# A change to a kernel

A Trainium2 kernel in raw Bass. Each change is traced through the code before it is run; then its result is given, and at the end why.

## The inputs

From the reference program:

~~~python
kernel_name = 'mk_seq_preln_d1_jaxref_r4_48d2ce'
~~~

The reference program's inputs, by name, type and shape:

~~~text
L0_attn_x: float32 [4, 2048, 256]
L0_attn_ln_w: float32 [256]
L0_attn_ln_b: float32 [256]
L0_attn_W_in: float32 [256, 1024]
L0_attn_conv_w: float32 [512, 1, 4]
L0_attn_conv_b: float32 [512]
L0_attn_W_xproj: float32 [512, 144]
L0_attn_W_dt: float32 [16, 512]
L0_attn_b_dt: float32 [512]
L0_attn_A_log: float32 [512, 64]
L0_attn_D: float32 [512]
L0_attn_W_out: float32 [512, 256]
L0_ffn_w_gate: int32 [768, 256]
L0_ffn_w_up: int32 [768, 256]
L0_ffn_w_down: int32 [256, 768]
~~~

## The kernel

This version passes the check below. Parts that the changes do not touch are left out, as marked.

~~~python
from contextlib import ExitStack
import concourse.bass as bass
from concourse import mybir
ALU = mybir.AluOpType
ACT = mybir.ActivationFunctionType
F32 = mybir.dt.float32
BF16 = mybir.dt.bfloat16
I32 = mybir.dt.int32
P = 128
BATCH, SEQ, DM = 4, 2048, 256
DI, NS, RANK, TAPS = 512, 64, 16, 4
HID = 768
TOK = BATCH * SEQ
EPS = 1e-5
WSCALE = 1.0 / 127.0
TW = 512
NT = TOK // TW
TPB = SEQ // TW
SUB = TW // P
KD = DM // P
MI = DI // P
MH = HID // P
N_TURNS = 3 * KD * MH
T = 32
NF = TOK // T
HALVES, ROWS, SLOTS = 2, 8, 16
PAIRS = DI // 2
TH = T // 2
# ... lines 29 to 31 left out
GROUPS = 8
LEAD = 5
GP = 2
PARTS, PLACES = 3, 5
COMBOS = [(i, j) for i in range(PARTS) for j in range(PARTS) if i + j < 4]
NCB = len(COMBOS)
COPIES = (2, 2, 1, 1)
WSTEPS = 4
# ... lines 40 to 42 left out
NG = DI // P
# ... lines 44 to 51 left out
def norm_stage(nc, d, xnT):
    with ExitStack() as ctx:
# ... lines 54 to 100 left out
        def over_pairs(eng, pair):
            with eng.Fori(0, NT // 4) as jj:
# ... lines 103 to 107 left out
        def _(sp):
# ... lines 109 to 113 left out
            for w, name in enumerate(("w_gate", "w_up")):
# ... lines 115 to 120 left out
            places = [(c, h, half) for c in range(NCB) for h in range(2) for half in range(HALVES)]
            for i in range(NT):
# ... lines 123 to 130 left out
                here = places[(i - 3) * len(places) // (NT - 3):(i - 2) * len(places) // (NT - 3)]
                for c, h, half in here:
                    dst = bass.AP(image, (c * 2 + h) * row + half * SLOTS * P + h * NS,
                                  [[SLOTS * row, ROWS], [P, SLOTS], [1, NS]])
                    at = h * PAIRS + half * P
                    src = d["a_parts"][COMBOS[c][0], at:at + P, :]
                    sp.dma_start(dst, src.rearrange("(s k) n -> k s n", k=ROWS)).then_inc(placed, 16)
            sp.wait_ge(placed, 16 * len(places))
        @block.vector
        def _(dve):
            def layernorm(j, s, k, src):
                for g in range(SUB):
                    nc.vector.bn_stats(stats[:, s, k, g, :], src[:, g, :]).then_inc(stats_done, 1)
# ... lines 144 to 162 left out
            a_steps(nc.vector.tensor_tensor(a[:, :, :], a[:, :, :], a_split[:, 0], ALU.subtract))
            a_steps(nc.vector.tensor_copy(a_split[:, 1], a[:, :, :]))
            a_steps(nc.vector.tensor_tensor(a_split[:, 2], a[:, :, :], a_split[:, 1], ALU.subtract))
# ... lines 166 to 182 left out
        def _(pool):
# ... lines 184 to 189 left out
            pool.sem_inc(res_done, 4)
# ... lines 191 to 203 left out
        def _(pe):
            pe.wait_ge(w_cast, 2)
            for n in range(N_TURNS):
                if n % 4 == 0 and n >= 8:
                    pe.wait_ge(w_read, n // 4 - 1)
                w, at = turned_from(n)
                last = nc.tensor.transpose(turn_bank[:, n // 4 % 2, n % 4 * P:(n % 4 + 1) * P], w_bf[:, w, at:at + P],
# ... lines 211 to 214 left out
            pe.sem_inc(tr_done, 2)
            with pe.Fori(0, NT // 2) as j:
# ... lines 217 to 225 left out
        def _(act):
            act.sem_inc(tr_read, 4)
            act.sem_inc(res_stored[0], 16)
            act.sem_inc(res_stored[1], 16)
# ... lines 230 to 237 left out
            for q in range(N_TURNS // 4):
                act.wait_ge(w_turned, q + 1)
                nc.scalar.activation(w_t[:, q * 4 * P:(q + 1) * 4 * P], turn_bank[:, q % 2, 0:4 * P], ACT.Identity
# ... lines 241 to 244 left out
            def scaled(j, s, k, src, dst, done):
                act.wait_ge(shift_done, j * 4 + k * 2 + s + 1)
                for g in range(SUB):
                    nc.scalar.activation(dst[:, g, :], src[:, g, :], ACT.Identity, bias=shift[:, s, k, g:g + 1],
                                         scale=rstd[:, s, k, g:g + 1]).then_inc(done, 1)
            def turned_out(j, s):
                act.wait_ge(tr_done, j * 2 + s + 3)
                for k in range(KD):
                    nc.scalar.activation(xnT[:, k, bass.ds((j * 2 + s) * TW, TW)], tr[:, s, k, :], ACT.Identity,
# ... lines 254 to 266 left out
            for s in range(2):
                act.wait_ge(res_stored[s], 16 * (NT // 2 + 1))
            act.wait_ge(w_t_stored, 16)
def project_stage(nc, d, xnT):
    with ExitStack() as ctx:
# ... lines 272 to 275 left out
        w_in = sb("p_w_in", [P, KD, 2 * DI])
        w_x = sb("p_w_x", [P, MI, RANK + 4 * NS])
        w_dt = sb("p_w_dt", [RANK, DI])
# ... lines 279 to 289 left out
        b_turn = sb("p_b_turn", [P, SUB, NCB, NS], BF16)
        c_out = sb("p_c_out", [P, TW])
        u_turn = sb("p_u_turn", [P, PARTS, SUB, DI])
# ... lines 293 to 295 left out
        w1 = sb("p_w1", [P, MI, TW])
        lw = sb("p_lw", [P, MI, TW])
        du = sb("p_du", [P, MI, TW])
        dparts = sb("p_dparts", [P, 3, MI, TW], BF16)
        uparts = sb("p_uparts", [P, 3, MI, TW], BF16)
# ... lines 301 to 318 left out
        delta_done = sem("delta_done")
        du_done = sem("du_done")
        d1_done, dr_done, d2_done = sem("d1_done"), sem("dr_done"), sem("d2_done")
        d3_done = sem("d3_done")
        u1_done, ur_done, u2_done = sem("u1_done"), sem("ur_done"), sem("u2_done")
        u3_done = sem("u3_done")
        b1_done, br_done, b2_done, b3_done = sem("b1_done"), sem("br_done"), sem("b2_done"), sem("b3_done")
        ident_ready = sem("ident_ready")
        cleared = sem("cleared")
        turned = sem("turned")
# ... lines 329 to 332 left out
        dparts_stored = sem("dparts_stored")
# ... lines 334 to 336 left out
        def over_tiles(eng, step):
            def batch(b, last):
                for c in range(TPB):
                    def at(c):
                        if c < TPB:
                            return b * TPB + c, c, b
                        return None if last else ((b + 1) * TPB + (c - TPB), c - TPB, b + 1)
                    step(b * TPB + c, c, b, at(c + 1), at(c + 2))
            with eng.Fori(0, BATCH - 1) as b:
                batch(b, False)
            batch(BATCH - 1, True)
        @block.sync
        def _(sp):
            wx = d["W_xproj"].rearrange("(m p) n -> p m n", p=P)
            sp.dma_start(w_in[:, :, :], d["W_in"].rearrange("(k p) n -> p k n", p=P)).then_inc(weights, 16)
            sp.dma_start(w_x[:, :, 0:RANK], wx[:, :, 0:RANK]).then_inc(weights, 16)
            for r in range(4):
                at, frm = RANK + NS * r, RANK + NS * (r // 2)
                sp.dma_start(w_x[:, :, at:at + NS], wx[:, :, frm:frm + NS]).then_inc(weights, 16)
            sp.dma_start(w_dt[:, :], d["W_dt"]).then_inc(weights, 16)
            sp.dma_start(conv_w[:, :, :], d["conv_w"].rearrange("(m p) o k -> p m (o k)", p=P)).then_inc(weights, 16)
            sp.dma_start(conv_b[:, :], d["conv_b"].rearrange("(m p) -> p m", p=P),
                         allow_slow_non_contiguous=True).then_inc(weights, 16)
            sp.dma_start(b_dt[:, :], d["b_dt"].rearrange("(m p) -> p m", p=P),
                         allow_slow_non_contiguous=True).then_inc(weights, 16)
            def tile_of(dram, i):
                return dram.rearrange("(m p) t -> p m t", p=P)[:, :, bass.ds(i * TW, TW)]
            def front_stores(i, c, b):
                sp.wait_ge(in_read, i * 8 + 10)
                sp.dma_start(tile_of(d["sz"], i), sz[:, :, :]).then_inc(sz_stored, 16)
                sp.wait_ge(u_ready, i * 4 + 8)
# ... lines 368 to 374 stand in the diff
                for part in range(3):
                    sp.wait_ge(turn_read, i * 11 + 13 + 2 * part)
                    for k, (_, j) in enumerate(COMBOS):
                        if j == part and k < PLACES:
                            sp.dma_start(d["u_rows"][rows, k, :].rearrange("(s p) q -> p s q", p=P),
                                         u_turn[:, j, :, :].bitcast(BF16)).then_inc(turns_stored[j], 16)
                sp.wait_ge(turn_read, i * 11 + 22)
                sp.dma_start(d["b_rows"][rows].rearrange("(s p) c n -> p s c n", p=P),
                             b_turn[:, :, :, :]).then_inc(turns_stored[3], 16)
                if not last_one:
                    sp.dma_start(d["C"][:, rows], c_out[:, :]).then_inc(c_stored, 16)
            def step(i, c, b, ahead1, ahead2):
                turn_stores(i)
                if ahead1:
                    front_stores(*ahead1)
                back_stores(i, c, b)
            front_stores(0, 0, 0)
            sp.wait_ge(cleared, 4)
            over_tiles(sp, step)
            turn_stores(NT)
            back_stores(NT, 0, BATCH)
            turn_stores(NT + 1, True)
# ... lines 397 to 403 stand in the diff
        @block.tensor
        def _(pe):
            pe.wait_ge(weights, 16 * n_weights)
            def front(i, m):
                pe.wait_ge(in_read, i * 8 + m + 1)
                for k in range(KD):
                    last = nc.tensor.matmul(in_bank[:, m % 2, :], w_in[:, k, m * P:(m + 1) * P],
                                            xnT[:, k, bass.ds(i * TW, TW)], start=(k == 0), stop=(k == KD - 1))
                last.then_inc(in_ready, 1)
            def back(i, c, b):
                def rows(bank, lo, n):
                    for m in range(MI):
                        last = nc.tensor.matmul(bk_bank[0:n, bank, :], w_x[:, m, lo:lo + n], u[:, c % 2, m, :],
                                                start=(m == 0), stop=(m == MI - 1))
                    last.then_inc(back_ready, 1)
                pe.wait_ge(u_ready, i * 4 + 8)
                pe.wait_ge(back_read, i * 7 + 7)
                rows(2, 0, RANK)
                for m in range(MI):
                    pe.wait_ge(back_read, i * 7 + (8, 8, 9, 10)[m])
                    nc.tensor.matmul(bk_bank[:, (3, 2)[m % 2], :], w_dt[:, m * P:(m + 1) * P], dtr[:, :],
                                     start=True, stop=True).then_inc(back_ready, 1)
                rows(0, RANK, 2 * NS)
                rows(1, RANK + 2 * NS, 2 * NS)
            def turn(i, g):
                if g == 0:
                    pe.wait_ge(u3_done, i + 1)
                    pe.wait_ge(b3_done, i + 1)
                pe.wait_ge(turn_read, i * 11 + (9, 11, 12, 13, 14, 15, 16, 17)[g])
                for n in range(8 if g < 7 else 4):
                    if g < 6:
                        at = (2 * (g % 2) + n // 4) * P
                        src = uparts[:, g // 2, n % 4, at:at + P]
                    else:
                        src = b_parts[:, 2 * (g - 6) + n // 4, n % 4 * P:(n % 4 + 1) * P]
                    last = nc.tensor.transpose(turn_bank[:, g % 2, n * P:(n + 1) * P], src, ident[:, :])
                last.then_inc(turned, 1)
            def step(i, c, b, ahead1, ahead2):
                for m in range(8):
                    if ahead1:
                        front(ahead1[0], m)
                    turn(i, m)
                back(i, c, b)
            pe.wait_ge(ident_ready, 2)
            pe.wait_ge(cleared, 2)
            for m in range(8):
                front(0, m)
            over_tiles(pe, step)
            for i in (NT, NT + 1):
                for g in range(8):
                    turn(i, g)
        @block.scalar
        def _(act):
            act.sem_inc(in_read, 2)
            act.sem_inc(back_read, 7)
            act.sem_inc(u_ready, 4)
            for s in range(2):
                act.sem_inc(u_stored[s], 16)
            act.sem_inc(sz_stored, 16)
            for j in range(4):
                act.sem_inc(turns_stored[j], 16 * COPIES[j])
            act.sem_inc(turn_read, 11)
            act.wait_ge(weights, 16 * n_weights)
            def front(i, m):
                if m == 0:
                    act.wait_ge(xi_free, i + 1)
                if m == MI:
                    act.wait_ge(sz_stored, i * 16 + 16)
                act.wait_ge(in_ready, i * 8 + m + 1)
                if m < MI:
                    nc.scalar.activation(xi[:, m, TAPS - 1:TAPS - 1 + TW], in_bank[:, m % 2, :],
# ... lines 475 to 480 stand in the diff
                for m in range(MI):
                    act.wait_ge(conv_done, i * 4 + m + 1)
                    nc.scalar.activation(u[:, c % 2, m, :], acc[:, m, :], ACT.Silu,
                                         bias=conv_b[:, m:m + 1]).then_inc(u_ready, 1)
            def step(i, c, b, ahead1, ahead2):
                for m in range(8):
                    if ahead1:
                        front(ahead1[0], m)
                    take_turn(i, m)
                if ahead1:
                    middle(*ahead1)
                act.wait_ge(back_ready, i * 7 + 1)
                nc.scalar.activation(dtr[:, :], bk_bank[0:RANK, 2, :], ACT.Identity).then_inc(back_read, 1)
                act.wait_ge(delta_done, i + 1)
                for m in range(MI):
# ... lines 496 to 503 stand in the diff
                nc.scalar.activation(lw[:, :, :], w1[:, :, :], ACT.Ln).then_inc(ln_done, 1)
                act.wait_ge(back_ready, i * 7 + 6)
                act.wait_ge(br_done, i + 1)
                nc.scalar.activation(b_in[:, :], bk_bank[:, 0, :], ACT.Identity).then_inc(back_read, 1)
                act.wait_ge(c_stored, i * 16 + 16)
                act.wait_ge(back_ready, i * 7 + 7)
                nc.scalar.activation(c_out[:, :], bk_bank[:, 1, :], ACT.Identity).then_inc(back_read, 1)
            def take_turn(i, g):
                if g % 2 == 0:
                    each = 16 * COPIES[g // 2]
                    act.wait_ge(turns_stored[g // 2], i * each + each)
                act.wait_ge(turned, i * 8 + g + 1)
                if g < 6:
                    s = 2 * (g % 2)
                    nc.scalar.activation(u_turn[:, g // 2, s:s + 2, :].rearrange("p s q -> p (s q)"),
                                         turn_bank[:, g % 2, :], ACT.Identity).then_inc(turn_read, 1)
                else:
                    n, places = ((2, (0, 1, 2)), (1, (6, 7)))[g - 6]
                    for at in places:
# ... lines 523 to 528 stand in the diff
            over_tiles(act, step)
# ... lines 530 to 538 stand in the diff
            nc.vector.memset(c_out[:, :], 0.0).then_inc(cleared, 1)
            nc.vector.memset(xi[:, :, 0:TAPS - 1], 0.0).then_inc(xi_free, 1)
            dve.wait_ge(weights, 16 * n_weights)
            def front(i, c, b):
                dve.wait_ge(xi_free, i + 1)
                for k in range(TAPS):
                    for m in range(MI):
                        tap, wk = xi[:, m, k:k + TW], conv_w[:, m, k:k + 1]
                        if k == 0:
                            dve.wait_ge(in_read, i * 8 + 3 + m)
                            dve.wait_ge(u_ready, i * 4 + m + 1)
                            nc.vector.tensor_scalar(acc[:, m, :], tap, wk, None, ALU.mult).then_inc(conv_step, 1)
                        else:
                            dve.wait_ge(conv_step, i * 12 + (k - 1) * 4 + m + 1)
                            nc.vector.scalar_tensor_tensor(
                                out=acc[:, m, :], in0=tap, scalar=wk, in1=acc[:, m, :], op0=ALU.mult,
                                op1=ALU.add).then_inc(conv_step if k < TAPS - 1 else conv_done, 1)
                dve.wait_ge(conv_done, i * 4 + 4)
                if c + 1 < TPB:
                    nc.vector.tensor_copy(xi[:, :, 0:TAPS - 1], xi[:, :, TW:TW + TAPS - 1]).then_inc(xi_free, 1)
                else:
                    nc.vector.memset(xi[:, :, 0:TAPS - 1], 0.0).then_inc(xi_free, 1)
            def softplus(i, c):
                dve.wait_ge(exp_done, i + 1)
                dve.wait_ge(d3_done, i + 1)
                nc.vector.tensor_scalar(w1[:, :, :], ex[:, :, :], 1.0, None, ALU.add).then_inc(w1_done, 1)
                dve.wait_ge(w1_done, i + 1)
                nc.vector.scalar_tensor_tensor(out=ex[:, :, :], in0=w1[:, :, :], scalar=1.0, in1=ex[:, :, :],
                                               op0=ALU.subtract, op1=ALU.subtract).then_inc(tail_done, 1)
                dve.wait_ge(tail_done, i + 1)
                dve.wait_ge(ln_done, i + 1)
                nc.vector.tensor_tensor(lw[:, :, :], lw[:, :, :], ex[:, :, :], ALU.subtract).then_inc(log_done, 1)
                dve.wait_ge(log_done, i + 1)
                nc.vector.scalar_tensor_tensor(out=lw[:, :, :], in0=v[:, :, :], scalar=0.0, in1=lw[:, :, :],
                                               op0=ALU.max, op1=ALU.add).then_inc(delta_done, 1)
                dve.wait_ge(u3_done, i + 2)
# ... lines 575 to 593 stand in the diff
                dve.wait_ge(b3_done, i + 2)
                nc.vector.tensor_copy(b_parts[:, 0], b_in[:, :]).then_inc(b1_done, 1)
                dve.wait_ge(b1_done, i + 1)
                nc.vector.tensor_tensor(b_rest[:, :], b_in[:, :], b_parts[:, 0], ALU.subtract).then_inc(br_done, 1)
                dve.wait_ge(br_done, i + 2)
# ... lines 599 to 610 stand in the diff
            dve.wait_ge(in_ready, NT * 8)
            nc.vector.memset(xnT[:, :, :], 0.0)
        @block.gpsimd
        def _(pool):
            pool.sem_inc(u3_done, 2)
            pool.sem_inc(d3_done, 1)
            pool.sem_inc(br_done, 1)
            pool.sem_inc(b3_done, 2)
            pool.sem_inc(du_done, 2)
            nc.gpsimd.memset(ident[:, :], 0.0).then_inc(ident_ready, 1)
            pool.wait_ge(ident_ready, 1)
            nc.gpsimd.affine_select(out=ident[:, :], in_=ident[:, :], compare_op=ALU.not_equal, fill=1.0, base=0,
                                    pattern=[[-1, P]], channel_multiplier=1).then_inc(ident_ready, 1)
def scan_stage(nc, d, xnT):
    with ExitStack() as ctx:
        def sb(name, shape, dt=F32):
            return ctx.enter_context(nc.sbuf_tensor(name, shape, dt))
        def sem(name):
            return ctx.enter_context(nc.semaphore(name))
        H = sb("s_h", [P, 2, PAIRS, TH])
        decay = sb("s_decay", [P, 3, BLOCKS, PT, TH])
        carry = sb("s_carry", [P, CPS, PT])
        first = sb("s_first", [P, 2, PAIRS])
        seed = sb("s_seed", [P, CPS, PT])
        none = sb("s_none", [P, PT])
        x1 = xnT[:, :, :].rearrange("p k t -> p (k t)").bitcast(BF16)
        x1 = x1.rearrange("p (g r f j t) -> p g r f j t", g=2, r=ROWS, f=HALVES, j=SLOTS)
        x2 = sb("s_x2", [P, 2, 4, 4, PAIRS, 2], BF16)
        w2 = sb("s_w2", [P, 2, 8, P], BF16)
        Cs = sb("s_c", [P, 2, 2 * T])
        window = sb("s_window", [P, 2, T * WIN])
        a_w = sb("s_a", [P, HALVES, SLOTS, P], BF16)
        yout = sb("s_y", [P, 2, 2, PAIRS])
        a_bank = ctx.enter_context(nc.psum_tensor("s_abank", [P, 2, GP, ROWS, T], F32))
# ... lines 645 to 647 left out
        rows_loaded = [sem("rows_loaded0"), sem("rows_loaded1")]
# ... lines 649 to 665 left out
        def over_chunks(eng, chunk):
            with eng.Fori(0, NF // 4) as it:
                for c in range(4):
                    chunk(it, it * 4 + c, c)
        def over_chunks_peeled(eng, chunk):
            with eng.Fori(0, NF // 4 - 1) as it:
                for c in range(4):
                    chunk(it, it * 4 + c, c)
            for c in range(4):
                chunk(NF // 4 - 1, NF - 4 + c, c, c == 3)
        @block.sync
        def _(sp):
            sp.dma_start(a_w[:, :, :, :].rearrange("p f j m -> p (f j m)"), d["a_image"]).then_inc(a_loaded, 16)
            deltas = d["delta_rows"].rearrange("c (h f j r) t -> r (c h) f j t", h=2, f=HALVES, r=ROWS)
            us = d["u_rows"].rearrange("(b r) c (h q) -> r (c h) b q", r=8, h=2)
            def widened(r, lo, f):
                src = us[r, 2 * lo:2 * lo + 8, bass.ds(f * 4 + 2 * TW // 8, 4), :]
                return src if r % 2 else bass.AP(src.tensor, src.offset + 1, src.ap)
            bs = d["b_rows"].rearrange("(b r) c n -> (r c) b n", r=8)
            def store_y(f, s, taken):
                sp.wait_ge(y_cleared, 1)
                sp.wait_ge(y_read, taken)
                to = d["y"][bass.ds(f * T + (Y_PAD - 3 * T), T), :]
                to = to.rearrange("(x a t) (h q) -> a (t h) x q", x=2, a=4, h=2)
                for ct in range(4):
                    sp.dma_start(to[ct], yout[32 * ct:32 * ct + WIN, s, :, :]).then_inc(y_stored[s], 16)
            def chunk(it, f, c):
                g = c // 2
                if c % 2 == 0:
# ... lines 695 to 702 stand in the diff
                    sp.wait_ge(w2_cleared, 1)
                    for h in range(2):
                        sp.dma_start(w2[h:P:2, g, :, h * NS:(h + 1) * NS],
                                     bs[:, bass.ds(f * 4 + 2 * TW // 8, 8), :]).then_inc(rows_loaded[g], 16)
                sp.wait_ge(x2_cleared, c % 2 + 1)
                for r in range(8):
                    for lo in range(2):
                        at = 16 * r + 8 * lo
                        sp.dma_start(x2[at:at + 8, c % 2, r // 2].rearrange("p e q t -> p e (q t)"),
                                     widened(r, lo, f)).then_inc(u_loaded[c % 2], 16)
                store_y(f, c % 2, f * 2 + 1)
            over_chunks(sp, chunk)
            for f in range(NF, NF + 3):
                store_y(f, f % 2, min(2 * f + 1, 2 * NF + 4))
            for s in range(2):
                sp.wait_ge(y_stored[s], 64 * (NF // 2 + 2 - s))
        @block.tensor
        def _(pe):
            pe.sem_inc(u_ready, 16)
            pe.sem_inc(a_ready, 64)
            pe.wait_ge(y_read, 2)
            pe.sem_inc(y_ready, 1)
            pe.wait_ge(a_loaded, 16)
            def contract(f, s, x, parts):
                if 0 in parts:
                    pe.wait_ge(scan_done, f * TILES + 4 * x + 8)
                    pe.wait_ge(window_ready, f * 2 + 2 * x + 6)
                    pe.wait_ge(y_read, f * 2 + x + 3)
                of, at = (s, 0) if x else (1 - s, TH)
                for tt in parts:
                    for ct in range(4):
                        t = ct * WSTEPS + tt
                        last = nc.tensor.matmul(y_bank[32 * ct:32 * ct + WIN, 1 - x, :],
                                                window[:, of, (at + t) * WIN:(at + t + 1) * WIN], H[:, 1 - x, :, t],
                                                start=(tt == 0), stop=(tt == WSTEPS - 1))
                if WSTEPS - 1 in parts:
                    last.then_inc(y_ready, 1)
# ... lines 740 to 746 stand in the diff
                        j = j0 + GP * b + jj
                        last = nc.tensor.matmul(a_bank[:, b, jj], a_w[:, half, j, :],
                                                x1[:, g, :, half, j, s * T:(s + 1) * T], start=True, stop=True)
                    last.then_inc(a_ready, 1)
            def firsts(it, f, c, x):
                g, s = c // 2, c % 2
                if x == 0:
                    pe.wait_ge(u_loaded[s], it * 512 + g * 256 + 256)
                pe.wait_ge(first_read, f * 2 + x + 1)
                nc.tensor.matmul(first_bank[:, :, :], w2[:, g, 4 * s + 2 * x, :], x2[:, s, 0, 2 * x],
                                 start=True, stop=True).then_inc(first_ready, 1)
            def chunk(it, f, c, last_one=False):
                s, g = c % 2, c // 2
                for k in range(TILES):
                    n, x, p = f * TILES + k, k // BLOCKS, k % BLOCKS
                    if k == 0:
                        firsts(it, f, c, 1)
                    if k == 4 and not last_one:
                        firsts(it + (c + 1) // 4, f + 1, (c + 1) % 4, 0)
                    pe.wait_ge(scan_done, n + 7)
                    for b in range(2):
                        q = PT * p + 32 * b
                        for e in range(2):
                            dst = u_bank[:, k % 2, 32 * b:32 * b + 32, 8 * e:8 * e + 8]
                            last = nc.tensor.matmul(dst.rearrange("p q (a t) -> p a q t", t=2), w2[:, g, 4 * s + 2 * x + e, :],
                                                    x2[:, s, :, 2 * x + e, q:q + 32, :], start=True, stop=True)
                    last.then_inc(u_ready, 1)
                    if k + LEAD < GROUPS:
                        logits(it, f, c, k + LEAD)
                    elif not last_one:
                        logits(it + (c + 1) // 4, f + 1, (c + 1) % 4, k + LEAD - GROUPS)
# ... lines 778 to 785 left out
        def _(act):
            act.sem_inc(exp_done, 2)
            act.sem_inc(first_read, 1)
            def take_y(f, s, x):
# ... lines 790 to 792 left out
                nc.scalar.activation(yout[:, s, x, :], y_bank[:, x, :], ACT.Identity).then_inc(y_read, 1)
            def exps(f, c, kk):
                n, p, at = f * GROUPS + kk, kk // 2, 32 * (kk % 2)
                step = 1 + c % 2
                act.wait_ge(scan_done, f * TILES + 1 + p)
                for b in range(2):
                    act.wait_ge(a_ready, n * 2 + b + 65)
                    dst = decay[:, 0:step + 1:step, p, at + 16 * b:at + 16 * b + 16, :]
# ... lines 801 to 803 left out
            def firsts(f, x):
                act.wait_ge(first_ready, f * 2 + x + 1)
                nc.scalar.activation(first[:, x, :], first_bank[:, :, 0], ACT.Identity).then_inc(first_read, 1)
            def chunk(it, f, c, last_one=False):
                for k in range(TILES):
# ... lines 809 to 811 left out
                    nc.scalar.activation(u_bank[:, k % 2, :, 0], seed[:, k % CPS, :], ACT.Identity).then_inc(seeded, 1)
# ... lines 813 to 823 left out
                exps(0, 0, kk)
            firsts(0, 0)
            over_chunks_peeled(act, chunk)
            for x in range(2):
                take_y(NF, NF % 2, x)
        @block.vector
        def _(dve):
            nc.vector.memset(window[:, :, :], 0.0).then_inc(window_ready, 6)
            nc.vector.memset(yout[:, :, :, :], 0.0).then_inc(y_cleared, 1)
            nc.vector.memset(y_bank[:, :, :], 0.0).then_inc(y_read, 2)
            nc.vector.memset(w2[:, :, :, :], 0.0).then_inc(w2_cleared, 1)
            for s in range(2):
                nc.vector.memset(x2[:, s], 0.0).then_inc(x2_cleared, 1)
            def chunk(it, f, c):
                for k in range(TILES):
                    n, x, p = f * TILES + k, k // BLOCKS, k % BLOCKS
                    if p == 0:
                        dve.wait_ge(y_ready, f * 2 + x + 1)
                    dve.wait_ge(carried, n * 3 + 3)
                    dve.wait_ge(seeded, n + 1)
                    nc.vector.tensor_tensor_scan(
                        H[:, x, PT * p:PT * p + PT, :].rearrange("p q t -> p (q t)"),
                        decay[:, x * (1 + c % 2), p].rearrange("p q t -> p (q t)"),
                        u_bank[:, k % 2].rearrange("p q t -> p (q t)"), 0.0,
                        ALU.mult, ALU.add).then_inc(scan_done, 1)
            over_chunks(dve, chunk)
        @block.gpsimd
        def _(pool):
            nc.gpsimd.memset(H[:, 1], 0.0).then_inc(scan_done, 8)
            nc.gpsimd.memset(none[:, :], 0.0).then_inc(none_ready, 1)
# ... lines 854 to 860 stand in the diff
                    w = window[NS * h:NS * h + NS, s, :]
                    dst = bass.AP(w.tensor, w.offset + h, [list(w.ap[0]), [WSTEPS * WIN, T // WSTEPS], [WIN + 2, WSTEPS]])
                    at = slice(NS * h, NS * h + NS)
                    src = Cs[at, g, s * T:(s + 1) * T].rearrange("p (a c) -> p a c", c=WSTEPS)
                    nc.gpsimd.tensor_tensor(dst, src, none[at, 0:T].rearrange("p (a c) -> p a c", c=WSTEPS),
                                            ALU.add).then_inc(window_ready, 1)
                    pool.wait_ge(window_ready, f * 2 + 7 + h)
            def chunk(it, f, c, fresh=False):
                s = c % 2
                for k in range(TILES):
                    n, x, p = f * TILES + k, k // BLOCKS, k % BLOCKS
                    before = none[:, :] if fresh and x == 0 else H[:, 1 - x, PT * p:PT * p + PT, TH - 1]
                    decays = decay[:, x * (1 + s), p, :, 0]
                    pool.wait_ge(exp_done, f * 16 + 4 * p + 6)
                    pool.wait_ge(scan_done, n + 5)
                    nc.gpsimd.tensor_tensor(carry[:, k % CPS, :], decays, before, ALU.mult).then_inc(carried, 1)
                    if p == 0:
                        pool.wait_ge(first_read, f * 2 + x + 2)
                    pool.wait_ge(carried, n * 3 + 1)
                    nc.gpsimd.tensor_tensor(seed[:, k % CPS, :], carry[:, k % CPS, :],
                                            first[:, x, PT * p:PT * p + PT], ALU.add).then_inc(carried, 1)
                    nc.gpsimd.tensor_tensor(decays, none[:, :], none[:, :], ALU.mult).then_inc(carried, 1)
                    if k == 1:
                        lay_window(it, f, c, n)
            per = NF // 4 // BATCH
            with pool.Fori(0, BATCH) as b:
                for c in range(4):
                    chunk(b * per, b * (4 * per) + c, c, fresh=c == 0)
                with pool.Fori(1, per) as i:
                    for c in range(4):
                        chunk(b * per + i, (b * per + i) * 4 + c, c)
def output_stage(nc, d):
    with ExitStack() as ctx:
# ... lines 894 to 905 left out
        y = sb("o_y", [P, SUB, DI])
# ... lines 907 to 910 left out
        x1 = sb("o_x1", [P, 2, SUB, DM])
# ... lines 912 to 948 left out
        def over_tiles(eng, first, second):
            for k in range(3):
                first(0, 0, k)
            def step(i, s):
                for k in range(3):
                    first(i + 1, 1 - s, k)
                    second(i, s, k)
            with eng.Fori(0, NT // 2 - 1) as j:
                for s in range(2):
                    step(j * 2 + s, s)
            step(NT - 2, 0)
            for k in range(3):
                second(NT - 1, 1, k, True)
        @block.sync
        def _(sp):
            def tile_of(dram, i):
                return dram.rearrange("(m p) t -> p m t", p=P)[:, :, bass.ds(i * TW, TW)]
# ... lines 966 to 980 left out
            with sp.Fori(0, NT - 2) as i:
                load(i + 2)
                store(i)
            store(NT - 2)
            store(NT - 1)
            sp.wait_ge(out_stored, 16 * (NT + 1))
        @block.tensor
        def _(pe):
            pe.wait_ge(consts, 3)
            pe.sem_inc(tr_ready, 4)
            pe.sem_inc(gu_ready, MH)
            pe.sem_inc(proj_ready, 1)
            pe.sem_inc(down_ready, 1)
            pe.wait_ge(w_loaded, 64)
            pe.wait_ge(w_wide, 1)
            def first(i, s, k):
# ... lines 997 to 1023 left out
            def second(i, s, k, last_tile=False):
# ... lines 1025 to 1036 left out
                else:
                    pe.wait_ge(hid_done, i * 6 + 12)
                    pe.wait_ge(x1_done, NT + 1 if last_tile else i + 3)
# ... lines 1040 to 1044 left out
            over_tiles(pe, first, second)
        @block.scalar
        def _(act):
# ... lines 1048 to 1054 left out
            act.sem_inc(out_stored, 16)
            def first(i, s, k):
# ... lines 1057 to 1059 left out
                for kk in range(KD):
                    act.wait_ge(tr_ready, i * 6 + 9 + kk)
                    nc.scalar.activation(xparts[:, 0, kk, :], tr[:, kk, :], ACT.Identity).then_inc(xpart1, 1)
                for kk in range(KD):
                    act.wait_ge(xrest_done, i * 2 + 3 + kk)
                    nc.scalar.activation(xparts[:, 1, kk, :], xrest[:, kk, :], ACT.Identity).then_inc(xpart2, 1)
# ... lines 1066 to 1073 left out
            over_tiles(act, first, second)
        @block.vector
        def _(dve):
            dve.wait_ge(w_loaded, 64)
            nc.vector.tensor_copy(wd[:, :, :], wd_bf[:, :, :]).then_inc(w_wide, 1)
            dve.sem_inc(xrest_done, 2)
            dve.sem_inc(y_taken, 4)
            dve.sem_inc(gated, 4)
            dve.sem_inc(x1_done, 1)
            dve.sem_inc(hid_done, MH)
            dve.sem_inc(out_done, 2)
            def first(i, s, k):
# ... lines 1086 to 1097 left out
                if k == 1:
                    dve.wait_ge(res_loaded, i * 16 + 16)
                    dve.wait_ge(proj_ready, i + 2)
                    nc.vector.tensor_tensor(x1[:, s], ob[:, :, :], res[:, :, :], ALU.add).then_inc(x1_done, 1)
                    dve.wait_ge(x1_done, i + 2)
                    for g in range(SUB):
                        nc.vector.bn_stats(stats[:, g, :], x1[:, s, g, :]).then_inc(stats_done, 1)
# ... lines 1105 to 1112 left out
                    for g in range(SUB):
                        nc.vector.tensor_scalar(xf[:, g, :], x1[:, s, g, :], mv[:, g, 0:1], rstd[:, g:g + 1],
                                                ALU.subtract, ALU.mult).then_inc(xf_done, 1)
                if k == 2:
                    for kk in range(KD):
                        dve.wait_ge(xpart1, i * 2 + 1 + kk)
                        nc.vector.tensor_tensor(xrest[:, kk, :], tr[:, kk, :], xparts[:, 0, kk, :],
                                                ALU.subtract).then_inc(xrest_done, 1)
            def second(i, s, k, last_tile=False):
# ... lines 1122 to 1124 left out
                    for m in range(3 * k, 3 * k + 3):
                        dve.wait_ge(silu_done, i * MH + m + 1)
                        nc.vector.scalar_tensor_tensor(out=hid[:, m, :], in0=gu[:, m % 2, 1, :], scalar=WSCALE,
                                                       in1=sg[:, m % 2, :], op0=ALU.mult,
                                                       op1=ALU.mult).then_inc(hid_done, 1)
                else:
                    dve.wait_ge(down_ready, i + 2)
                    dve.wait_ge(out_stored, i * 16 + 16)
                    nc.vector.scalar_tensor_tensor(out=out[:, :, :], in0=ob[:, :, :], scalar=WSCALE, in1=x1[:, s],
                                                   op0=ALU.mult, op1=ALU.add).then_inc(out_done, 1)
            over_tiles(dve, first, second)
        @block.gpsimd
        def _(pool):
            nc.gpsimd.memset(half[:, :], -0.5).then_inc(consts, 1)
            nc.gpsimd.memset(ident[:, :], 0.0).then_inc(consts, 1)
            pool.wait_ge(consts, 2)
            nc.gpsimd.affine_select(out=ident[:, :], in_=ident[:, :], compare_op=ALU.not_equal, fill=1.0, base=0,
                                    pattern=[[-1, P]], channel_multiplier=1).then_inc(consts, 1)
            with pool.Fori(0, NT) as i:
                pool.wait_ge(veps_done, i + 1)
                nc.gpsimd.tensor_tensor(rstd[:, :], veps[:, :], half[:, :], ALU.pow).then_inc(rstd_done, 1)
                for kk in range(KD):
                    pool.wait_ge(xpart2, i * 2 + 1 + kk)
                    nc.gpsimd.tensor_tensor(xparts[:, 2, kk, :], xrest[:, kk, :], xparts[:, 1, kk, :],
                                            ALU.subtract).then_inc(xpart3, 1)
def build(nc, d):
    d = dict(d)
    def scratch(name, shape, dt=F32):
        d[name] = nc.dram_tensor(f"scratch_{name}", shape, dt, kind="Internal").ap()
    scratch("res", [TOK, DM])
# ... lines 1155 to 1161 stand in the diff
    scratch("a_parts", [3, DI, NS], BF16)
    scratch("a_image", [P, HALVES * SLOTS * P], BF16)
    scratch("y", [TOK + Y_PAD, DI])
    with nc.sbuf_tensor("xnT", [P, KD, TOK], F32) as xnT:
        norm_stage(nc, d, xnT)
        project_stage(nc, d, xnT)
        scan_stage(nc, d, xnT)
    output_stage(nc, d)
_INS = ["x", "ln_w", "ln_b", "W_in", "conv_w", "conv_b", "W_xproj", "W_dt", "b_dt", "A_log", "D", "W_out"]
_FFN = ["w_gate", "w_up", "w_down"]
def kernel(**inputs):
    import numpy as np
    import concourse.bacc as bacc
    from concourse.bass_utils import run_bass_kernel_spmd
    nc = bacc.Bacc("TRN2", target_bir_lowering=False, num_devices=1, dynamic_dma_scratch_size=1024)
    arrays, d = {}, {}
    for name, key in [(n, f"L0_attn_{n}") for n in _INS] + [(n, f"L0_ffn_{n}") for n in _FFN]:
        a = np.ascontiguousarray(inputs[key])
        arrays[f"in_{name}"] = a
        d[name] = nc.dram_tensor(f"in_{name}", a.shape, mybir.dt.from_np(a.dtype), kind="ExternalInput").ap()
    d["x"] = d["x"].rearrange("b t c -> (b t) c")
    out = nc.dram_tensor("out", (BATCH, SEQ, DM), F32, kind="ExternalOutput").ap()
    d["out"] = out.rearrange("b t c -> (b t) c")
    build(nc, d)
    return run_bass_kernel_spmd(nc, [arrays], core_ids=[0]).results[0]["out"]
~~~

## The check

Each version is built for the chip and then run in the instruction-level simulator with its race detector on. The run must end, and the outputs must be finite and agree with the reference within bounds. A version can fail by a data race, a semaphore race, a deadlock, NaN or inf, wrong values, a read of memory that it has not written, or a refusal by the build. The simulator fills memory that was never written with NaN and refuses most reads of bytes that still belong to an earlier tile.

## Change 1, to the kernel above

~~~diff
--- before.py
+++ after.py
@@ -368,7 +368,7 @@
                 sp.dma_start(tile_of(d["u"], i), u[:, c % 2]).then_inc(u_stored[c % 2], 16)
             def back_stores(i, c, b):
                 sp.wait_ge(d3_done, i + 1)
-                for k, (_, j) in reversed(list(enumerate(COMBOS))):
+                for k, (_, j) in reversed(list(enumerate(COMBOS[:PLACES]))):
                     sp.dma_start(tile_of(d["delta_rows"][k], i), dparts[:, j]).then_inc(dparts_stored, 16)
             def turn_stores(i, last_one=False):
                 rows = bass.ds(i * TW, TW)
@@ -397,7 +397,7 @@
             for s in range(2):
                 sp.wait_ge(u_stored[s], 16 * (NT // 2 + 1))
             sp.wait_ge(sz_stored, 16 * (NT + 1))
-            sp.wait_ge(dparts_stored, 16 * NCB * (NT + 1))
+            sp.wait_ge(dparts_stored, 16 * PLACES * (NT + 1))
             sp.wait_ge(c_stored, 16 * (NT + 1))
             for j in range(4):
                 sp.wait_ge(turns_stored[j], 16 * COPIES[j] * (NT + 3))
@@ -475,6 +475,12 @@
                                          ACT.Identity).then_inc(in_read, 1)
                 else:
                     nc.scalar.activation(sz[:, m - MI, :], in_bank[:, m % 2, :], ACT.Silu).then_inc(in_read, 1)
+            def second_delta(i):
+                act.wait_ge(dr_done, i + 1)
+                nc.scalar.activation(dparts[:, 1], w1[:, :, :], ACT.Identity).then_inc(d2_done, 1)
+            def second_u(i):
+                act.wait_ge(ur_done, i + 1)
+                nc.scalar.activation(uparts[:, 1], du[:, :, :], ACT.Identity).then_inc(u2_done, 1)
             def middle(i, c, b):
                 act.wait_ge(du_done, i + 1)
                 act.wait_ge(u_stored[c % 2], b * 32 + (c // 2) * 16 + 16)
@@ -496,8 +502,10 @@
                     act.wait_ge(back_ready, i * 7 + 2 + m)
                     nc.scalar.activation(v[:, m, :], bk_bank[:, (3, 2)[m % 2], :], ACT.Identity,
                                          bias=b_dt[:, m:m + 1]).then_inc(back_read, 1)
+                second_delta(i)
                 act.wait_ge(back_read, i * 7 + 12)
                 nc.scalar.activation(ex[:, :, :], v[:, :, :], ACT.Abs).then_inc(abs_done, 1)
+                second_u(i)
                 act.wait_ge(abs_done, i + 1)
                 nc.scalar.activation(ex[:, :, :], ex[:, :, :], ACT.Exp, scale=-1.0).then_inc(exp_done, 1)
                 act.wait_ge(w1_done, i + 1)
@@ -523,6 +531,7 @@
                         src = turn_bank[:, g % 2, 0:n * SUB * P].rearrange("p (c s m) -> p s c m", s=SUB, m=P)
                         nc.scalar.activation(b_turn[:, :, at:at + 3 * n - 2:3, :], src[:, :, :, 0:NS],
                                              ACT.Identity).then_inc(turn_read, 1)
+            act.wait_ge(cleared, 4)
             for m in range(8):
                 front(0, m)
             middle(0, 0, 0)
@@ -530,9 +539,14 @@
             for i in (NT, NT + 1):
                 for g in range(8):
                     take_turn(i, g)
+                if i == NT:
+                    second_delta(NT)
+                    second_u(NT)
         @block.vector
         def _(dve):
             dve.sem_inc(delta_done, 1)
+            nc.vector.memset(w1[:, :, :], 0.0).then_inc(dr_done, 1)
+            nc.vector.memset(du[:, :, :], 0.0).then_inc(ur_done, 1)
             nc.vector.memset(uparts[:, :, :, :], 0.0).then_inc(cleared, 1)
             nc.vector.memset(b_parts[:, :, :], 0.0).then_inc(cleared, 1)
             nc.vector.memset(dparts[:, :, :, :], 0.0).then_inc(cleared, 1)
@@ -575,19 +589,18 @@
                 dve.wait_ge(delta_done, i + 2)
                 nc.vector.tensor_tensor(du[:, :, :], lw[:, :, :], u[:, c % 2], ALU.mult).then_inc(du_done, 1)
             def split(i):
-                for src, rest, parts, free, first, whole, one, left, two, three, had in (
-                        (lw, w1, dparts, (dparts_stored, i * (16 * NCB) + 16 * NCB), delta_done, i + 2, d1_done, dr_done,
-                         d2_done, d3_done, 1),
-                        (du, du, uparts, (turned, i * 8 + 16), du_done, i + 3, u1_done, ur_done, u2_done, u3_done, 2)):
-                    dve.wait_ge(first, whole)
-                    dve.wait_ge(*free)
-                    nc.vector.tensor_copy(parts[:, 0], src[:, :, :]).then_inc(one, 1)
-                    dve.wait_ge(one, i + 1)
-                    nc.vector.tensor_tensor(rest[:, :, :], src[:, :, :], parts[:, 0], ALU.subtract).then_inc(left, 1)
-                    dve.wait_ge(left, i + 1)
-                    nc.vector.tensor_copy(parts[:, 1], rest[:, :, :]).then_inc(two, 1)
-                    dve.wait_ge(two, i + 1)
-                    nc.vector.tensor_tensor(parts[:, 2], rest[:, :, :], parts[:, 1], ALU.subtract).then_inc(three, 1)
+                dve.wait_ge(delta_done, i + 2)
+                dve.wait_ge(dparts_stored, i * (16 * PLACES) + 16 * PLACES)
+                nc.vector.tensor_copy(dparts[:, 0], lw[:, :, :]).then_inc(d1_done, 1)
+                dve.wait_ge(d1_done, i + 1)
+                nc.vector.tensor_tensor(w1[:, :, :], lw[:, :, :], dparts[:, 0], ALU.subtract).then_inc(dr_done, 1)
+                dve.wait_ge(du_done, i + 3)
+                dve.wait_ge(turned, i * 8 + 16)
+                nc.vector.tensor_copy(uparts[:, 0], du[:, :, :]).then_inc(u1_done, 1)
+                dve.wait_ge(u1_done, i + 1)
+                nc.vector.tensor_tensor(du[:, :, :], du[:, :, :], uparts[:, 0], ALU.subtract).then_inc(ur_done, 1)
+                dve.wait_ge(d2_done, i + 2)
+                nc.vector.tensor_tensor(dparts[:, 2], w1[:, :, :], dparts[:, 1], ALU.subtract).then_inc(d3_done, 1)
             def split_b(i):
                 dve.wait_ge(back_read, i * 7 + 13)
                 dve.wait_ge(turned, i * 8 + 16)
@@ -599,12 +612,16 @@
                 nc.vector.tensor_copy(b_parts[:, 1], b_rest[:, :]).then_inc(b2_done, 1)
                 dve.wait_ge(b2_done, i + 1)
                 nc.vector.tensor_tensor(b_parts[:, 2], b_rest[:, :], b_parts[:, 1], ALU.subtract).then_inc(b3_done, 1)
+            def split_last(i):
+                dve.wait_ge(u2_done, i + 2)
+                nc.vector.tensor_tensor(uparts[:, 2], du[:, :, :], uparts[:, 1], ALU.subtract).then_inc(u3_done, 1)
             def step(i, c, b, ahead1, ahead2):
                 softplus(i, c)
                 if ahead2:
                     front(*ahead2)
                 split(i)
                 split_b(i)
+                split_last(i)
             front(0, 0, 0)
             front(1, 1, 0)
             over_tiles(dve, step)
@@ -695,8 +712,10 @@
                     sp.wait_ge(a_ready, f * 16 + 32)
                     sp.wait_ge(window_ready, f * 2 + 2)
                     for r in range(ROWS):
-                        src = deltas[r, :, :, :, bass.ds(f * T + TW, 2 * T)]
-                        sp.dma_start(x1[16 * r:16 * r + 16, g, r], src).then_inc(rows_loaded[g], 16)
+                        for lo in range(2):
+                            at = 16 * r + 8 * lo
+                            src = deltas[r, 2 * lo:2 * lo + 8, :, :, bass.ds(f * T + TW, 2 * T)]
+                            sp.dma_start(x1[at:at + 8, g, r], src).then_inc(rows_loaded[g], 16)
                     sp.dma_start(Cs[:, g], d["C"][:, bass.ds(f * T + TW, 2 * T)]).then_inc(rows_loaded[g], 16)
                 sp.wait_ge(u_ready, f * TILES + 8)
                 if c % 2 == 0:
@@ -740,7 +759,7 @@
             def logits(it, f, c, kk):
                 g, s, half, j0, n = c // 2, c % 2, kk // 4, 4 * (kk % 4), f * GROUPS + kk
                 if kk == 0 and s == 0:
-                    pe.wait_ge(rows_loaded[g], it * 176 + 176)
+                    pe.wait_ge(rows_loaded[g], it * 304 + 304)
                 for b in range(2):
                     pe.wait_ge(exp_done, n * 2 + b + 1)
                     for jj in range(GP):
@@ -854,7 +873,7 @@
             pool.wait_ge(none_ready, 1)
             def lay_window(it, f, c, n):
                 s, g = c % 2, c // 2
-                pool.wait_ge(rows_loaded[g], it * 176 + 176)
+                pool.wait_ge(rows_loaded[g], it * 304 + 304)
                 pool.wait_ge(y_ready, f * 2 + 1)
                 pool.wait_ge(carried, n * 3 + 3)
                 for h in range(2):
@@ -1155,7 +1174,7 @@
     scratch("u", [DI, TOK])
     scratch("sz", [DI, TOK])
     scratch("C", [P, TOK + TW])
-    scratch("delta_rows", [NCB, DI, TOK + TW], BF16)
+    scratch("delta_rows", [PLACES, DI, TOK + TW], BF16)
     scratch("u_rows", [TOK + 2 * TW, PLACES, 2 * DI], BF16)
     scratch("b_rows", [TOK + 2 * TW, NCB, NS], BF16)
     scratch("w_turned", [P, N_TURNS * P], BF16)
~~~

### Trace

1. The hunks, in order:
- `back_stores`: loops over `COMBOS[:PLACES]`, 5 DMAs per tile in place of 8, reading `dparts[:, j]`.
- Final wait on `dparts_stored`: 16 * PLACES * (NT + 1).
- New ACT functions `second_delta` (reads `w1`, writes `dparts[:, 1]`, increments `d2_done`) and `second_u` (reads `du`, writes `uparts[:, 1]`, increments `u2_done`).
- ACT `step`: calls both, around the Abs.
- ACT: new `act.wait_ge(cleared, 4)`.
- ACT tail: both called once for NT. DVE start: memsets of `w1` and `du` increment `dr_done` and `ur_done`.
- `split` unrolled, second parts removed, `d2_done` wait now i + 2.
- `split_last` holds the third part of u, called after `split_b`.
- Scan: `x1` loaded by 16 DMAs of 8 partitions; `rows_loaded` waits 304 (two places).
- `delta_rows` has 5 places.

2. Do 5 places serve all 8 combos? COMBOS is (0,0),(0,1),(0,2),(1,0),(1,1),(1,2),(2,0),(2,1). The stored places have j = 0,1,2,0,1. With `lo` = 0, rows 0:8 give c = 0..3, j = 0,1,2,0. With `lo` = 1, rows 2:10 are places 1..4, j = 1,2,0,1, put on partitions 16r+8 onward, which are combos 4..7 with j = 1,2,0,1. These match. The 10 merged rows bound 2:10 exactly. In `d["delta_rows"]` the step of c is twice the step of h, so the merge holds.

3. Counts of `rows_loaded[g]` per trip: 16 DMAs for `x1`, one for `Cs`, two for `w2`, 19 * 16 = 304. Both waits agree. The last column is (NF-2)*32 + 512 + 64 = TOK + TW, in bounds.

4. Counts of `dparts_stored`: `back_stores` runs for 0..16, 17 * 80, equal to the final wait. `split(i)` waits (i+1)*80, which means back_stores 0..i have landed. This closes.

5. Does `dve.wait_ge(d2_done, i + 2)` deadlock? `second_delta(0)` gives 1, `second_delta(1)` gives 2. So `split(0)` waits for ACT step 1. Before `second_delta(1)`, ACT needs: `take_turn(1, g)`, where PE `turn(1, 0)` waits u3_done and b3_done at 2, both given by Pool; `middle(2)`, where du_done 3 is Pool's 2 plus `softplus(0)` and the convolution of tile 2 came from front(ahead2) of DVE step 0, before `split(0)`; delta_done 2, given by the initial 1 plus `softplus(0)`; dr_done 2, given by the memset and the subtraction in `split(0)` ahead of the wait. `sz_stored` 48 and `u_stored[0]` 32 come from SP step 0 and earlier. Then `second_u(1)` needs ur_done 2, given before DVE blocks. No cycle is present.

6. Tail: `second_delta(16)` waits dr_done 17, which `split(15)` gives; d2_done becomes 17, what `split(15)` awaits. `turn(16)` needs u3_done 17 = 2 + 15 calls of `split_last`, and ACT takes it before calling second_delta(NT). `turn(17)` needs 18, given after `second_u(16)`. This ends.

7. Is `w1` overwritten while ACT reads it? `softplus(i)` waits d3_done i+1, which for i >= 1 follows d2_done i+1, hence `second_delta(i)`. For i = 0 Pool gives d3_done, but `softplus(0)` also waits exp_done 1 from an Exp queued on ACT behind `second_delta(0)`; the Trainium skill calls the ScalarE queue strict FIFO. `du` closes likewise through exp_done for i = 0 and u3_done i+2 later.

8. Is `uparts[:, 1]` overwritten while PE reads it? `second_u(0)` comes after `take_turn(0, 7)`, so turned is 8 and turn(0) has finished. `turn(1, 2)` waits turn_read 11 + 12 = 23, while 22 are given by step 0; the 23rd is `take_turn(1, 0)`, behind `second_u(0)`. Middle trips: `turn(i+1)` waits u3_done i+2, set by `split_last(i-1)` after u2_done i+1, so `second_u(i)` is done. Closed.

9. Is `dparts[:, 1]` written while a store reads it? For i >= 1, `second_delta(i)` waits dr_done i+1, whose increment comes from `split(i-1)` after dparts_stored i*80, so back_stores 0..i-1 have landed; and `back_stores(i)` waits d3_done i+1, after that write. Trip 7: 560 bytes' worth of count, 7*80, and d3_done 8. Closed.

10. What of i = 0? `second_delta(0)` waits dr_done 1, which the memset of `w1` gives alone. `back_stores(0)` waits d3_done 1, which `pool.sem_inc(d3_done, 1)` gives alone. That store's DMAs k = 4 and k = 1 read `dparts[:, 1]`. Formerly this first overwrite was on DVE in `split(0)`, behind dparts_stored; that guard does not stand ahead of `second_delta(0)`.

11. Could another chain order them? SP reaches `back_stores(0)` after `front_stores(1)`, which waits in_read 18 and u_ready 12; ACT gives these in front(1) and `middle(1)`, before `second_delta(0)`. `turn_stores(0)` waits turn_read at most 22, also earlier on ACT. So the read does not follow the write. In the other direction, between `middle(1)` and `second_delta(0)` ACT waits back_ready 1..5, delta_done 1 and dr_done 1. PE `back(0)` waits u_ready 8 and back_read only; delta_done 1 is DVE's initial increment. None comes from dparts_stored. `cleared` 4 orders only the memset ahead of both.

12. Do they meet in time? After `middle(1)` ACT runs one `dtr` and four `v` activations, about 3 µs, then a 2048-element write of about 2 µs. SP at that point issues the u store, then five stores of `dparts`. The Trainium skill on DMA gives about 2 µs fixed per transfer and completion known only by the semaphore. Overlap is likely. The bytes are zeros both ways, so values stay right, yet the accesses are unordered.

13. Weighing: layout, counts, tail and steady trips close. The first trip leaves ACT's write of `dparts[:, 1]` unordered with the DMA read in `back_stores(0)`, on every schedule. The forecast is a data race in the project stage.

Verdict before the run: it fails with a data race (chance of passing: 6 in 100).

### Result

The version failed with a data race.

~~~text
RaceCondition: Single-core race (core 0)
WRITE(p_dparts) without proper synchronization with prior op READ(p_dparts) that updates dparts_stored to 64, but this WRITE only waited on dparts_stored >= 0. The prior op is SDMA packets on HWDGE queue of SP (qSPDynamicHW) engines 0,1,2,3,4,5,6,7,8,9,10,11,12,13,14,15 (#78 on engine 0).
Prior Instruction I-855 :  SP DMACopy out=[dt.bfloat16@scratch_delta_rows_set:R[SP_tmp_853][[8704, 128], [1114112, 4], [1, 512]], R64[SP_bcreg1_lo:SP_bcreg1_hi]] in=[dt.bfloat16@p_dparts_set+2048:[[6144, 128], [512, 4], [1, 512]], R64[SP_bcreg1_lo:SP_bcreg1_hi]] queue=qSPDynamicHW mode=Copy oob_is_err=True cce_op=AluOpType.bypass single_packet=False ant_dge_precooked=True  update:S[dparts_stored]+=16
Current Instruction I-2775 : ACT Activation wait:S[dr_done]>=R[Activation_tmp_2637] out=[dt.bfloat16@p_dparts_set+2048:[[6144, 128], [1, 2048]]] in=[dt.float32@p_w1_set:[[2048, 128], [1, 2048]], 0, 1, 0] func=ActivationFunctionType.Identity  update:S[d2_done]++1
~~~

## Trying a fix

Steps 10 and 11 found it. The message's READ reaches dparts_stored 64, the fourth store of `back_stores(0)`, place k = 1; its WRITE is `second_delta(0)` on `dparts[:, 1]`. The first store needs that write's d2_done; on SP the same wait suits every trip.

~~~diff
--- before.py
+++ after.py
@@ -369,4 +369,5 @@
             def back_stores(i, c, b):
                 sp.wait_ge(d3_done, i + 1)
+                sp.wait_ge(d2_done, i + 1)
                 for k, (_, j) in reversed(list(enumerate(COMBOS[:PLACES]))):
                     sp.dma_start(tile_of(d["delta_rows"][k], i), dparts[:, j]).then_inc(dparts_stored, 16)
~~~

`second_delta(0)` raises d2_done to 1 before any `dparts` store starts; later trips already follow it through d3_done. ACT reaches that write needing only `turn_stores(0)`, `front_stores(1)` and earlier stores from SP, so no cycle forms. The tail gives 17, which `back_stores(NT)` needs. Uncounted increments of d2_done come later on ACT, so they are ordered. The remaining risk is a second race, or a scan fault hidden by this stop. Chance of passing: 87 in 100.

The patched version passed the check.

The pass confirms that `sp.wait_ge(d2_done, i + 1)` closes the race without deadlock; the patched version was not run on a chip. It is a cure: it orders the two accesses on the first trip, and later trips had that order already. By the code, Pool could instead wait for `d2_done` 1 before giving `d3_done`, after `ident` is made and its other increments are given; that form was not run. The forecast's list of SP stores that ScalarE needs before that write is too long: of the tile stores it needs just the `sz` store of `front_stores(0)`. That no cycle forms still holds.

## Why change 1 failed

A write and a DMA's read of the same bytes must be ordered: for instance, the write waits, directly or through a chain of waits, on that DMA's semaphore, or the DMA's issuing engine waits for the write before it issues the DMA. In the passing kernel the copy to `parts[:, 1]` stood on DVE behind `dve.wait_ge(*free)`, which is 128 for i = 0. By the code the overwrite puts zeros over zeros, so a chip would keep its values (not run); only the checker objects.

The trace in hindsight. Steps 10 and 11 decided it. Step 10 named the k = 4 and k = 1 stores, and the message reports the latter. Recounting gives the same numbers: 17 * 80 = 1360 as the final count of `dparts_stored` (85 stores of 16), `d2_done` 17 awaited by `split(15)`, and `turn_read` 23 for `turn(1, 2)`. One wording is false: step 9's "560 bytes' worth of count" names a semaphore count, 7 * 80, and no bytes. Its ordering argument stands. Step 12's overlap is an estimate of time and the verdict does not need it. The failing run settles the doubt about the first trip. The patched version leaves the `uparts` waits as they were and passes, which agrees with step 8's closing.

To carry over. When a write moves to another engine, check that the wait guarding its overwrite against a DMA's read moves too or that another chain of waits orders the two, and trace the first trip with the initial semaphore increments, which can satisfy both sides at once.
